# A change to a kernel

A Trainium2 kernel in raw Bass. Each change is traced through the code before it is run; then its result is given, and at the end why.

## The inputs

The reference program's inputs, by name, type and shape:

~~~text
x: float32 [64, 256, 256]
ctx_768: float32 [64, 77, 192]
L0_xattn_Wq: float32 [256, 512]
L0_xattn_Wk: float32 [192, 512]
L0_xattn_Wv: float32 [192, 512]
L0_xattn_Wo: float32 [512, 256]
L0_xattn_bo: float32 [256]
L0_ffn_sim_matrix: float32 [256, 16]
L0_ffn_gates: float32 [16]
L0_ffn_q_proj: float32 [16, 256, 64]
L0_ffn_k_proj: float32 [16, 256, 64]
L0_ffn_v_proj: float32 [16, 256, 64]
L0_ffn_o_proj: float32 [16, 64, 256]
~~~

## The kernel

This version passes the check below. Parts that the changes do not touch are left out, as marked.

~~~python
import concourse.bass as bass
from concourse import mybir
from concourse.alu_op_type import AluOpType as ALU
from contextlib import ExitStack
F32 = mybir.dt.float32
F32R = mybir.dt.float32r
U32 = mybir.dt.uint32
ACT = mybir.ActivationFunctionType
AX = mybir.AxisListType
def xattn_moe_kernel(nc, x, ctx_in, Wq, Wk, Wv, Wo, bo, sim_matrix, gates, q_proj, k_proj, v_proj, o_proj, out):
    B, T, C = x.shape
    NC, DC = ctx_in.shape[1:]
    P = 128
    NT = T // P
    CC = C // P
    INNER = Wq.shape[1]
    D = 64
# ... lines 18 to 24 stand in the diff
    DK = DC // 2
    RG = 32
    EPS = 1e-5
    TINY = 1e-12
# ... lines 29 to 40 stand in the diff
    def a_at(n, fill):
        return A_FILLS * n + fill + 1
    def b_at(n, fill):
        return B_FILLS * n + fill + 1
    def c_at(n, fill):
        return C_FILLS * n + fill + 1
    def b_read(n, fill):
# ... lines 48 to 55 stand in the diff
        return per_batch * n + which + 1
    def known(n):
        return isinstance(n, int)
# ... lines 59 to 61 left out
    with es:
        def sb(name, shape, dt=F32):
            return es.enter_context(nc.sbuf_tensor(name, shape, dt))
        def split(name, shape):
            return sb(name + "_hi", shape, F32R), sb(name + "_lo", shape, F32R)
        def sem(name):
            return es.enter_context(nc.semaphore(name))
        wq = split("wq", [P, CC, INNER])
        wk = split("wk", [DK, 2, INNER])
        wv = split("wv", [DK, 2, INNER])
        wo = split("wo", [P, HC, C])
        wqkv = split("wqkv", [P, CC, E, QKV])
        wo2 = split("wo2", [P, EP, C])
        wsim = split("wsim", [P, CC, E])
        bo_all = sb("bo_all", [P, C])
        sig = sb("sig", [P, E])
# ... lines 78 to 87 stand in the diff
        x2a = sb("x2a", [P, NT, C])
        x2b = sb("x2b", [P, NT, C])
        x2n = sb("x2n", [P, NT, C])
# ... lines 91 to 94 left out
        rn = sb("rn", [P, 3, NT])
        ct = sb("ct", [NC, DC])
# ... lines 97 to 110 stand in the diff
        z = sb("z", [P, NT, E])
        top = sb("top", [P, NT, 8])
# ... lines 113 to 120 left out
        w = sb("w", [P, NT, E])
        w_sum = sb("w_sum", [P, 2, NT])
        rw = sb("rw", [P, NT, E])
        rw_c = sb("rw_c", [P, NT, 2 * RG])
# ... lines 125 to 136 stand in the diff
        y = mix[:, EP - NT:EP, :]
        banks_a = [es.enter_context(nc.psum_tensor(f"bank_a{k}", [P, 512], F32)) for k in range(A_BANKS)]
        banks_b = [es.enter_context(nc.psum_tensor(f"bank_b{k}", [P, 512], F32)) for k in range(B_BANKS)]
        banks_c = [es.enter_context(nc.psum_tensor(f"bank_c{k}", [P, 512], F32)) for k in range(C_BANKS)]
        def bank_a(fill):
            return banks_a[fill % A_BANKS]
        def bank_b(fill):
            return banks_b[fill % B_BANKS]
        def bank_c(fill):
            return banks_c[fill % C_BANKS]
        a_fill, a_hi, a_evac = sem("a_fill"), sem("a_hi"), sem("a_evac")
        b_fill, b_hi, b_evac = sem("b_fill"), sem("b_hi"), sem("b_evac")
        c_fill, c_hi, c_evac = sem("c_fill"), sem("c_hi"), sem("c_evac")
        x_in, ct_in, y_out = sem("x_in"), sem("ct_in"), sem("y_out")
        ln_stats = [sem(f"ln_stats{k}") for k in (1, 2)]
        ln_var = [sem(f"ln_var{k}") for k in (1, 2)]
        ln_pow = [sem(f"ln_pow{k}") for k in (1, 2)]
# ... lines 154 to 165 stand in the diff
        pad_done = sem("pad_done")
        passed = sem("passed")
# ... lines 168 to 173 stand in the diff
        SP_COLS = EP * T // 2
        stage = [mix[:, k * EP // 2:(k + 1) * EP // 2, :].rearrange("p a b -> p (a b)") for k in range(2)]
        E4 = E // 4
# ... lines 177 to 182 left out
        def chunked_piece(dst, src, n):
            rows, cols = src.shape[0], src.shape[2]
# ... lines 185 to 240 left out
        def _(pe):
            def product(dst, lhs, rhs, start=True, stop=True):
                nc.tensor.matmul(dst, lhs[1], rhs[0], start=start, stop=False)
                nc.tensor.matmul(dst, lhs[0], rhs[1], start=False, stop=False)
                return nc.tensor.matmul(dst, lhs[0], rhs[0], start=False, stop=stop)
            def part(pair, *at_):
                return [t[at_] for t in pair]
            def ring_a(n, fill):
                if not (known(n) and n == 0 and fill < A_BANKS):
                    pe.wait_ge(a_evac, a_at(n, fill - A_BANKS))
            def ring_b(n, fill):
                if not (known(n) and n == 0 and fill < B_BANKS):
                    if fill >= B_BANKS:
                        pe.wait_ge(b_evac, b_read(n, fill - B_BANKS))
                    else:
                        pe.wait_ge(b_evac, b_read(n - 1, fill - B_BANKS + B_FILLS))
            def ring_c(n, fill):
                if not (known(n) and n == 0 and fill < C_BANKS):
                    if fill >= C_BANKS:
                        pe.wait_ge(c_evac, c_read(n, fill - C_BANKS))
                    else:
                        pe.wait_ge(c_evac, c_read(n - 1, fill - C_BANKS + C_FILLS))
# ... lines 263 to 265 left out
            def a_xT(n):
                ring_a(n, A_XT)
                pe.wait_ge(ln_done[0], at(NT, n, NT - 1))
                for cc in range(CC):
                    for t in range(NT):
                        last = nc.tensor.transpose(bank_a(A_XT)[:, cc * T + t * P:cc * T + (t + 1) * P],
                                                   xn[:, t, cc * P:(cc + 1) * P], ident[:, :])
                last.then_inc(a_fill, 1)
            def a_cT(n):
                ring_a(n, A_CT)
                pe.wait_ge(ct_in, 16 * (n + 1))
                for k in range(2):
                    last = nc.tensor.transpose(bank_a(A_CT)[0:DK, k * P:k * P + NC], ct[:, k * DK:(k + 1) * DK],
                                               ident[0:NC, 0:NC])
                last.then_inc(a_fill, 1)
            def a_q(n, j):
                fill = A_Q + j
                ring_a(n, fill)
                weights(n, W_Q)
                pe.wait_ge(a_evac, a_at(n, A_XT))
                for k in range(2):
                    hc = 2 * j + k
                    for cc in range(CC):
                        last = product(bank_a(fill)[:, k * T:(k + 1) * T],
                                       part(wq, slice(None), cc, slice(hc * P, (hc + 1) * P)),
                                       part(xT, slice(None), cc, slice(None)), cc == 0, cc == CC - 1)
                last.then_inc(a_fill, 1)
            def a_k(n):
# ... lines 294 to 357 stand in the diff
                ring_b(n, B_XT)
                pe.wait_ge(ln_done[1], at(NT, n, NT - 1))
                for cc in range(CC):
                    for t in range(NT):
                        last = nc.tensor.transpose(bank_b(B_XT)[:, cc * T + t * P:cc * T + (t + 1) * P],
                                                   x2n[:, t, cc * P:(cc + 1) * P], ident[:, :])
                last.then_inc(b_fill, 1)
            def b_route(n):
# ... lines 366 to 393 left out
            def c_s(n):
                ring_c(n, C_S)
                pe.wait_ge(c_evac, c_read(n, C_QK))
                for t in range(NT):
                    keys = (t + 1) * P
                    last = product(bank_c(C_S)[:, t * P:t * P + keys], part(qkT, slice(None), 0, slice(t * P, (t + 1) * P)),
                                   part(qkT, slice(None), 1, slice(0, keys)))
                last.then_inc(c_fill, 1)
            def c_pT(n):
                ring_c(n, C_PT)
                pe.wait_ge(p2_ready, at(NT, n, NT - 1))
# ... lines 405 to 434 stand in the diff
                last.then_inc(c_fill, 1)
            def c_y(n):
                ring_c(n, C_Y)
                weights(n, W_O2)
                for t in range(NT):
                    for ep in range(EP):
                        if t == 0 and ep % 2 == 0:
                            pe.wait_ge(mix_lo, at(4, n, ep // 2))
                        last = product(bank_c(C_Y)[:, t * C:(t + 1) * C],
# ... lines 444 to 453 left out
            def step(i):
                h, a, b, c = i + 1, i, i - 1, i - 2
                def do_a(fn, *k):
                    if on(a):
                        fn(a, *k)
                def do_b(*js):
                    for j in js:
                        if on(b):
                            b_qkv(b, j)
# ... lines 463 to 487 stand in the diff
                do_b(3)
# ... lines 489 to 510 stand in the diff
                do_b(13)
                if on(h):
# ... lines 513 to 523 left out
        def _(act):
# ... lines 525 to 530 left out
            def a_part(n, fill, dst, src):
                act.wait_ge(a_fill, a_at(n, fill))
                nc.scalar.activation(dst, src, copy).then_inc(a_hi, 1)
            def a_xT(n):
                a_part(n, A_XT, xT[0][:, :, :].rearrange("p a b -> p (a b)"), bank_a(A_XT)[:, :])
            def a_cT(n):
                if known(n) and n == 0:
                    act.wait_ge(pad_done, 2)
                src = bank_a(A_CT)[0:DK, 0:2 * P].rearrange("p (a b) -> p a b", a=2)
                a_part(n, A_CT, cT[0][:, :, 0:NC], src[:, :, 0:NC])
# ... lines 541 to 560 stand in the diff
            def b_exp(n):
                act.wait_ge(g_ready, at(1, n, 0))
                nc.scalar.activation(w[:, :, :], g[:, :, :], ACT.Exp).then_inc(e_ready, 1)
            def c_part(n, fill, dst, src):
                act.wait_ge(c_fill, c_at(n, fill))
                nc.scalar.activation(dst, src, copy).then_inc(c_hi, 1)
            def c_qk(n):
                c_part(n, C_QK, qkT[0][:, :, :].rearrange("p a b -> p (a b)"), bank_c(C_QK)[0:D, :])
            def c_exp(n):
                for t in range(NT):
# ... lines 571 to 583 stand in the diff
            def step(i):
                h, a, b, c = i + 1, i, i - 1, i - 2
# ... lines 586 to 614 stand in the diff
            for i in range(-1, 3):
                step(i)
# ... lines 617 to 621 left out
        def _(dve):
            V = nc.vector
            V.memset(expo[:, 0:NT], -0.5).then_inc(consts, 1)
# ... lines 625 to 634 stand in the diff
            V.tensor_copy(sim_n[:, :], bank_b(B_ROUTE)[:, 0:E]).then_inc(sim_norm, 1)
            dve.wait_ge(sim_norm, 3)
            V.tensor_scalar(sim_n[:, :], sim_n[:, :], TINY, None, ALU.max).then_inc(sim_norm, 1)
            dve.wait_ge(sim_norm, 4)
            V.reciprocal(sim_n[:, :], sim_n[:, :]).then_inc(sim_step, 1)
# ... lines 640 to 668 left out
            def ln_b(k, n, src, dst):
                dve.wait_ge(ln_pow[k], at(1, n, 0))
                for t in range(NT):
                    V.tensor_scalar(dst[:, t, :], src[:, t, :], mv[k][:, t, 0:1], pow_out[k][:, 0, t:t + 1],
                                    ALU.subtract, ALU.mult).then_inc(ln_done[k], 1)
            def ln1_a(n):
                dve.wait_ge(x_in, 16 * (n + 1))
                ln_a(0, n, xt)
            def ln1_b(n):
                if not (known(n) and n == 0):
                    dve.wait_ge(a_fill, a_at(n - 1, A_XT))
                ln_b(0, n, xt, xn)
            def ln2_a(n):
                dve.wait_ge(a_evac, a_at(n, A_Y))
                ln_a(1, n, x2a)
            def ln2_b(n):
                if not (known(n) and n == 0):
                    dve.wait_ge(b_fill, b_at(n - 1, B_XT))
                ln_b(1, n, x2a, x2n)
                V.tensor_tensor(rn[:, 0, :], pow_out[1][:, 0, :], pow_out[1][:, 1, :], ALU.mult).then_inc(rn_step, 1)
# ... lines 689 to 692 left out
            def a_part(n, fill, pair, src):
                dve.wait_ge(a_hi, a_hi_at(n, fill))
                V.tensor_tensor(pair[1], src, pair[0].bitcast(F32), ALU.subtract).then_inc(a_evac, 1)
            def flat(pair, *at_):
                return [t[at_].rearrange("p a b -> p (a b)") for t in pair]
            def a_xT(n):
                a_part(n, A_XT, flat(xT, slice(None), slice(None), slice(None)), bank_a(A_XT)[:, :])
            def a_cT(n):
                src = bank_a(A_CT)[0:DK, 0:2 * P].rearrange("p (a b) -> p a b", a=2)
# ... lines 702 to 729 stand in the diff
                if not (known(n) and n == 0):
                    dve.wait_ge(x2_moved, at(1, n - 1, 0))
                V.tensor_tensor(x2a[:, :, :].rearrange("p a b -> p (a b)"), bank_a(A_Y)[:, :],
                                xb[:, :, :].rearrange("p a b -> p (a b)"), ALU.add).then_inc(a_evac, 1)
# ... lines 734 to 737 left out
            def b_route(n):
# ... lines 739 to 777 left out
            def c_part(n, fill, which, pair, src):
                dve.wait_ge(c_hi, at(3, n, which))
                V.tensor_tensor(pair[1], src, pair[0].bitcast(F32), ALU.subtract).then_inc(c_evac, 1)
            def c_qk(n):
                c_part(n, C_QK, 0, flat(qkT, slice(None), slice(None), slice(None)), bank_c(C_QK)[0:D, :])
            def c_s(n):
                dve.wait_ge(c_fill, c_at(n, C_S))
                apart(dve)
                for t in range(NT):
                    keys = slice(t * P, t * P + (t + 1) * P)
                    V.tensor_tensor_reduce(out=p2[:, keys], in0=bank_c(C_S)[:, keys], in1=causal[:, T - (t + 1) * P:T],
# ... lines 789 to 812 stand in the diff
                                aT2[:, :].unsqueeze(1).to_broadcast([P, 2, T]), ALU.mult).then_inc(c_evac, 1)
            def c_y(n):
                dve.wait_ge(c_fill, c_at(n, C_Y))
                dve.wait_ge(x2_moved, at(1, n, 0))
                V.tensor_tensor(y[:, :, :].rearrange("p a b -> p (a b)"), bank_c(C_Y)[:, :],
                                x2b[:, :, :].rearrange("p a b -> p (a b)"), ALU.add).then_inc(c_evac, 1)
            def step(i):
                h, a, b, c = i + 1, i, i - 1, i - 2
# ... lines 821 to 877 stand in the diff
            for i in range(-1, 3):
# ... lines 879 to 884 left out
        def _(pool):
            G = nc.gpsimd
# ... lines 887 to 911 left out
            def ln_pow_step(k, n):
                pool.wait_ge(ln_var[k], at(k + 1, n, k))
                m = (k + 1) * NT
                src = pow_in[k][:, :, :].rearrange("p a b -> p (a b)")[:, 0:m]
                dst = pow_out[k][:, :, :].rearrange("p a b -> p (a b)")[:, 0:m]
# ... lines 917 to 920 left out
                G.tensor_tensor(dst, src, expo[:, 0:m], ALU.pow).then_inc(ln_pow[k], 1)
            def a_xb(n):
                pool.wait_ge(x_in, 16 * (n + 1))
                if known(n) and n == 0:
                    pool.wait_ge(small_in, 48)
                else:
                    pool.wait_ge(a_evac, a_at(n - 1, A_Y))
                G.tensor_tensor(xb[:, :, :], xt[:, :, :], bo_all[:, :].unsqueeze(1).to_broadcast([P, NT, C]),
                                ALU.add).then_inc(xb_ready, 1)
            def x2_move(n):
                pool.wait_ge(a_evac, a_at(n, A_Y))
                if not (known(n) and n == 0):
                    pool.wait_ge(c_evac, c_read(n - 1, C_Y))
                apart(pool)
                G.tensor_copy(x2b[:, :, :], x2a[:, :, :]).then_inc(x2_moved, 1)
            def b_route(n):
                pool.wait_ge(idx_ready, at(3, n, 2))
                apart(pool)
                G.tensor_scalar(z_top[:, :], top[:, :, 0], 0.0, None, ALU.max).then_inc(pool_step, 1)
                G.tensor_scalar(idle[:, :], top[:, :, 0], 0.0, None, ALU.is_le).then_inc(pool_step, 1)
# ... lines 941 to 957 left out
            def b_rw(n):
                pool.wait_ge(w_sum_ready, at(2, n, 1))
                if not (known(n) and n == 0):
                    pool.wait_ge(rw_c_ready, at(2, n - 1, 1))
                G.tensor_tensor(rw[:, :, :], w[:, :, :], w_sum[:, 1, :].unsqueeze(2).to_broadcast([P, NT, E]),
                                ALU.mult).then_inc(rw_ready, 1)
# ... lines 964 to 970 stand in the diff
            def b_sum(n, t):
                pool.wait_ge(b_evac, b_read(n, B_QKV + (t + 1) * EP - 1))
                if not (known(n) and n == 0):
                    pool.wait_ge(v2_ready, at(2, n - 1, 1))
                    pool.wait_ge(c_fill, c_at(n - 1, C_QK))
                G.tensor_tensor(qkv[:, t, :], acc[:, t, 0, :], acc[:, t, 1, :], ALU.add).then_inc(qkv_ready, 1)
            def c_v(n):
                pool.wait_ge(qkv_ready, at(NT, n, NT - 1))
# ... lines 979 to 987 stand in the diff
                                mixs[0].bitcast(F32)[:, 2 * j:2 * j + 2, :], ALU.subtract).then_inc(mix_lo, 1)
            def step(i):
                h, a, b, c = i + 1, i, i - 1, i - 2
                def do(n, fn, *k):
                    if on(n):
                        fn(n, *k)
# ... lines 994 to 1001 stand in the diff
                do(b, b_sum, 0)
# ... lines 1003 to 1031 left out
~~~

## The check

Each version is built for the chip and then run in the instruction-level simulator with its race detector on. The run must end, and the outputs must be finite and agree with the reference within bounds. A version can fail by a data race, a semaphore race, a deadlock, NaN or inf, wrong values, a read of memory that it has not written, or a refusal by the build. The simulator fills memory that was never written with NaN and refuses most reads of bytes that still belong to an earlier tile. The race detector takes semaphore waits and drains, with what follows from them, as order. Queue order serves between TensorE's matmuls and transposes, except in the row-tile case below; on another engine it does not order a compute instruction's write after an earlier compute instruction's read, whatever the distance. It also counts as data races, when nothing orders them, two engines on one PSUM bank and 32-partition quadrant, reads included; two matmuls from different row tiles of one tiling mode into one bank and quadrant; and two Pool instructions in which different Q7 cores both read or both write the same 16 partitions, the cores being counted from each operand's start partition. A wait on an engine's compute instruction covers its earlier compute instructions. Most reads of SBUF or PSUM bytes last written under another tensor's name are refused, padding included.

## Change 1, to the kernel above

~~~diff
--- before.py
+++ after.py
@@ -18,7 +18,6 @@
     H = INNER // D
     HC = INNER // P
     NCE = NC + NC % 2
-    DV = D + 2
     E = sim_matrix.shape[1]
     QKV = 3 * D
     EP = E // 2
@@ -29,12 +28,12 @@
     SCALE = D ** -0.5
     MASKED = -1e30
     BIG = 3e38
-    A_XT, A_CT, A_Q, A_K, A_V, A_S, A_AT, A_Y = 0, 1, 2, 4, 5, 6, 18, 20
-    A_PT, A_PV = (10, 11, 14, 15), (12, 13, 16, 17)
-    A_FILLS, A_BANKS = 21, 3
+    A_XT, A_CT, A_Q, A_K, A_V, A_KT, A_S, A_Y = 0, 1, 2, 4, 5, 6, 7, 17
+    A_PT, A_PV = (11, 12, 14, 15), (13, 16)
+    A_FILLS, A_BANKS = 18, 3
     B_XT, B_ROUTE, B_QKV = 0, 1, 2
     B_FILLS, B_BANKS = B_QKV + NT * EP, 3
-    C_QK, C_S, C_PT, C_PV, C_AT, C_RW, C_Y = 0, 1, 2, 3, 4, 5, 9
+    C_QK, C_S, C_RT, C_PT, C_PV, C_RW, C_Y = 0, 1, 2, 3, 4, 5, 9
     C_FILLS, C_BANKS = 10, 2
     assert A_FILLS % A_BANKS == 0 and B_FILLS % B_BANKS == 0 and C_FILLS % C_BANKS == 0
     HB = H // 2
@@ -48,8 +47,8 @@
         return (B_QKV + 2 * NT * EP) * n + (fill + 1 if fill < B_QKV else 2 * fill)
     def c_read(n, fill):
         return (C_FILLS + 1) * n + fill + (1 if fill < C_S else 2)
-    A_HI = {A_XT: 0, A_CT: 1, A_Q: 2, A_Q + 1: 3, A_K: 4, A_V: 5, A_PT[0]: 6, A_PT[1]: 7, A_PT[2]: 8,
-            A_PT[3]: 9, A_AT: 10, A_AT + 1: 11}
+    A_HI = {fill: k for k, fill in enumerate((A_XT, A_CT, A_Q, A_Q + 1, A_K, A_V, A_KT, A_PT[0], A_PT[1], A_PV[0],
+                                              A_PT[2], A_PT[3], A_PV[1]))}
     def a_hi_at(n, fill):
         return len(A_HI) * n + A_HI[fill] + 1
     def at(per_batch, n, which):
@@ -78,10 +77,7 @@
         ident = sb("ident", [P, P])
         causal = sb("causal", [P, T])
         expo = sb("expo", [P, 2 * NT])
-        iota_i = sb("iota_i", [P, E], mybir.dt.int32)
         iota = sb("iota", [P, E])
-        sim_n = sb("sim_n", [P, E])
-        half_e = sb("half_e", [P, E])
         xt = sb("xt", [P, NT, C])
         xb = sb("xb", [P, NT, C])
         xn = sb("xn", [P, NT, C])
@@ -97,14 +93,13 @@
         xT = split("xT", [P, CC, T])
         cT = split("cT", [DK, 2, NCE])
         qT = split("qT", [P, HC, T])
-        kT = split("kT", [P, HC, NCE])
-        v = split("v", [NC, H, DV])
+        kT = split("kT", [P, HC, 2, NCE])
+        v = split("v", [NC, HC, 3, D])
         s_max = sb("s_max", [P, 2 * NT, HB])
         probs = sb("probs", [P, NT, H, NC])
-        pT = split("pT", [NC, H, P])
-        r_sum = sb("r_sum", [P, 2 * NT, HB])
-        attn = sb("attn", [P, NT, HC, 2, D])
-        aT = split("aT", [P, NT, HC, P])
+        pT = split("pT", [NC, HB, T])
+        p_sum = sb("p_sum", [P, 2, 2, NT, HB])
+        aT = split("aT", [P, HC, T])
         x2T = split("x2T", [P, CC, T])
         rwT = sb("rwT", [2 * RG, T], F32R)
         sel = sb("sel", [2 * RG, EP, P], F32R)
@@ -125,12 +120,11 @@
         acc = sb("acc", [P, NT, 2, QKV])
         qkv = sb("qkv", [P, NT, QKV])
         qkT = split("qkT", [D, 2, T])
-        v2 = split("v2", [P, NT, D])
+        v2 = split("v2", [P, NT, 2, D])
         m2 = sb("m2", [P, NT])
         p2 = sb("p2", [P, P + T])
         p2_sum = sb("p2_sum", [P, 2, NT])
         p2T = split("p2T", [P, 3, P])
-        attn2 = sb("attn2", [P, NT, 2, D])
         aT2 = sb("aT2", [P, T])
         mix = sb("mix", [P, EP, T])
         mixs = split("mixs", [P, EP, T])
@@ -154,12 +148,12 @@
         ln_done = [sem(f"ln_done{k}") for k in (1, 2)]
         rn_step = sem("rn_step")
         xb_ready, x2_moved = sem("xb_ready"), sem("x2_moved")
-        s_max_ready, p_ready, r_sum_ready = sem("s_max_ready"), sem("p_ready"), sem("r_sum_ready")
+        s_max_ready, p_exp, p_sum_ready, p_ready = sem("s_max_ready"), sem("p_exp"), sem("p_sum_ready"), sem("p_ready")
         top_ready, idx_ready = sem("top_ready"), sem("idx_ready")
         pool_step = sem("pool_step")
         g_ready, e_ready, w_ready, w_sum_ready = sem("g_ready"), sem("e_ready"), sem("w_ready"), sem("w_sum_ready")
         rw_ready, rw_c_ready, qkv_ready, v2_ready = sem("rw_ready"), sem("rw_c_ready"), sem("qkv_ready"), sem("v2_ready")
-        p2_ready, r2_ready, aT2_ready = sem("p2_ready"), sem("r2_ready"), sem("aT2_ready")
+        p2_exp, p2_sum_ready, p2_ready = sem("p2_exp"), sem("p2_sum_ready"), sem("p2_ready")
         mix_hi, mix_lo = sem("mix_hi"), sem("mix_lo")
         consts, wt_in, wt_hi, wt_ready = sem("consts"), [sem("wt_in0"), sem("wt_in1")], sem("wt_hi"), sem("wt_ready")
         small_in, sig_step, sim_step, sim_norm = sem("small_in"), sem("sig_step"), sem("sim_step"), sem("sim_norm")
@@ -168,6 +162,9 @@
         setup = acc[:, :, :, :].rearrange("p a b c -> p (a b c)")
         ones = setup[:, 0:P]
         sim_raw, sim_sq = [setup[:, P + k * CC * E:P + (k + 1) * CC * E].rearrange("p (a b) -> p a b", a=CC) for k in range(2)]
+        sim_n, half_e, iota_i = [setup[:, P + (2 * CC + k) * E:P + (2 * CC + k + 1) * E] for k in range(3)]
+        iota_i = iota_i.bitcast(mybir.dt.int32)
+        k_rows = probs[:, :, :, :].rearrange("p a b c -> p (a b c)")[0:NC, 0:INNER]
         sel_raw = probs[:, :, :, :].rearrange("p a b c -> p (a b c)")[0:2 * RG, 0:EP * P]
         def apart(eng):
             eng.sem_inc(passed, 1)
@@ -294,64 +291,61 @@
                 ring_a(n, A_K)
                 weights(n, W_K)
                 pe.wait_ge(a_evac, a_at(n, A_CT))
-                for hc in range(HC):
-                    dst = bank_a(A_K)[:, hc * NCE:(hc + 1) * NCE]
-                    hs = slice(hc * P, (hc + 1) * P)
-                    for k in range(2):
-                        last = product(dst, part(wk, slice(None), k, hs), part(cT, slice(None), k, slice(None)), k == 0, k == 1)
+                for k in range(2):
+                    last = product(bank_a(A_K)[0:NC, :], part(cT, slice(None), k, slice(0, NC)),
+                                   part(wk, slice(None), k, slice(None)), k == 0, k == 1)
                 last.then_inc(a_fill, 1)
             def a_v(n):
                 ring_a(n, A_V)
                 weights(n, W_V)
-                dst = bank_a(A_V)[0:NC, :]
-                for k in range(2):
-                    last = product(dst, part(cT, slice(None), k, slice(0, NC)), part(wv, slice(None), k, slice(None)),
-                                   k == 0, k == 1)
+                for k in range(2):
+                    last = product(bank_a(A_V)[0:NC, :], part(cT, slice(None), k, slice(0, NC)),
+                                   part(wv, slice(None), k, slice(None)), k == 0, k == 1)
+                last.then_inc(a_fill, 1)
+            def a_kT(n):
+                ring_a(n, A_KT)
+                pe.wait_ge(a_evac, a_at(n, A_K))
+                for hc in range(HC):
+                    last = nc.tensor.transpose(bank_a(A_KT)[:, hc * NCE:hc * NCE + NC], k_rows[:, hc * P:(hc + 1) * P],
+                                               ident[0:NC, 0:NC])
                 last.then_inc(a_fill, 1)
             def a_s(n, j):
-                fill, t = A_S + j, j // 2
+                fill, half, t = A_S + j, j // 2, j % 2
                 ring_a(n, fill)
-                pe.wait_ge(a_evac, a_at(n, A_K))
-                for k in range(HB):
-                    h = 2 * k + j % 2
-                    rows = slice((h % 2) * D, (h % 2 + 1) * D)
-                    last = product(bank_a(fill)[:, k * NCE:(k + 1) * NCE],
-                                   part(qT, rows, h // 2, slice(t * P, (t + 1) * P)), part(kT, rows, h // 2, slice(None)))
+                if known(n) and n == 0:
+                    pe.wait_ge(pad_done, 4)
+                pe.wait_ge(a_evac, a_at(n, A_KT))
+                for k in range(2):
+                    hc = 2 * half + k
+                    last = product(bank_a(fill)[:, k * 2 * NCE:(k + 1) * 2 * NCE],
+                                   part(qT, slice(None), hc, slice(t * P, (t + 1) * P)),
+                                   [w_[:, hc, :, :].rearrange("p a b -> p (a b)") for w_ in kT])
                 last.then_inc(a_fill, 1)
             def a_pT(n, j):
-                fill, t = A_PT[j], j // 2
+                fill, half, t = A_PT[j], j // 2, j % 2
                 ring_a(n, fill)
-                pe.wait_ge(p_ready, at(2 * NT, n, j))
+                pe.wait_ge(p_ready, at(2, n, half))
                 for k in range(HB):
-                    last = nc.tensor.transpose(bank_a(fill)[0:NC, k * P:(k + 1) * P],
-                                               probs[:, t, (j % 2) * HB + k, :], ident[:, :])
+                    last = nc.tensor.transpose(bank_a(fill)[0:NC, k * P:(k + 1) * P], probs[:, t, half * HB + k, :], ident[:, :])
                 last.then_inc(a_fill, 1)
-            def a_pv(n, j):
-                fill, t = A_PV[j], j // 2
+            def a_pv(n, half):
+                fill = A_PV[half]
                 ring_a(n, fill)
-                if known(n) and n == 0:
-                    pe.wait_ge(pad_done, 3)
-                pe.wait_ge(a_evac, a_at(n, A_PT[j]))
-                for k in range(HB):
-                    h = 2 * k + j % 2
-                    last = product(bank_a(fill)[:, k * DV:(k + 1) * DV],
-                                   part(pT, slice(None), (j % 2) * HB + k, slice(None)), part(v, slice(None), h, slice(None)))
-                last.then_inc(a_fill, 1)
-            def a_aT(n, t):
-                fill = A_AT + t
-                ring_a(n, fill)
-                pe.wait_ge(a_evac, a_at(n, A_PV[2 * t + 1]))
-                for hc in range(HC):
-                    last = nc.tensor.transpose(bank_a(fill)[:, hc * P:(hc + 1) * P],
-                                               attn[:, t, hc, :, :].rearrange("p a b -> p (a b)"), ident[:, :])
+                pe.wait_ge(a_evac, a_at(n, A_PT[2 * half + 1]))
+                for k in range(2):
+                    hc = 2 * half + k
+                    for odd in range(2):
+                        last = product(bank_a(fill)[:, k * T:(k + 1) * T],
+                                       [w_[:, hc, odd:odd + 2, :].rearrange("p a b -> p (a b)") for w_ in v],
+                                       part(pT, slice(None), 2 * k + odd, slice(None)), odd == 0, odd == 1)
                 last.then_inc(a_fill, 1)
             def a_y(n):
                 ring_a(n, A_Y)
                 weights(n, W_O)
-                pe.wait_ge(a_evac, a_at(n, A_AT + 1))
+                pe.wait_ge(a_evac, a_at(n, A_PV[1]))
                 for t in range(NT):
                     for hc in range(HC):
-                        last = product(bank_a(A_Y)[:, t * C:(t + 1) * C], part(aT, slice(None), t, hc, slice(None)),
+                        last = product(bank_a(A_Y)[:, t * C:(t + 1) * C], part(aT, slice(None), hc, slice(t * P, (t + 1) * P)),
                                        part(wo, slice(None), hc, slice(None)), hc == 0, hc == HC - 1)
                 last.then_inc(a_fill, 1)
             def b_xT(n):
@@ -405,30 +399,24 @@
                 for k in range(3):
                     last = nc.tensor.transpose(bank_c(C_PT)[:, k * P:(k + 1) * P], p2[:, k * P:(k + 1) * P], ident[:, :])
                 last.then_inc(c_fill, 1)
+            def c_rT(n):
+                ring_c(n, C_RT)
+                pe.wait_ge(rw_c_ready, at(2, n, 1))
+                apart(pe)
+                for t in range(NT):
+                    last = nc.tensor.transpose(bank_c(C_RT)[0:2 * RG, t * P:(t + 1) * P], rw_c[:, t, :], ident[:, :])
+                last.then_inc(c_fill, 1)
             def c_pv(n):
                 ring_c(n, C_PV)
                 pe.wait_ge(c_evac, c_read(n, C_PT))
                 pe.wait_ge(v2_ready, at(2, n, 1))
-                product(bank_c(C_PV)[:, 0:D], part(p2T, slice(None), 0, slice(None)), part(v2, slice(None), 0, slice(None)))
-                product(bank_c(C_PV)[:, D:2 * D], part(p2T, slice(None), 1, slice(None)),
-                        part(v2, slice(None), 0, slice(None)), True, False)
-                product(bank_c(C_PV)[:, D:2 * D], part(p2T, slice(None), 2, slice(None)),
-                        part(v2, slice(None), 1, slice(None)), False, True).then_inc(c_fill, 1)
-            def c_aT(n):
-                ring_c(n, C_AT)
-                pe.wait_ge(rw_c_ready, at(2, n, 1))
-                apart(pe)
-                for t in range(NT):
-                    nc.tensor.transpose(bank_c(C_AT)[0:2 * RG, T + t * P:T + (t + 1) * P], rw_c[:, t, :], ident[:, :])
-                pe.wait_ge(c_evac, c_read(n, C_PV))
-                for t in range(NT):
-                    last = nc.tensor.transpose(bank_c(C_AT)[:, t * P:(t + 1) * P],
-                                               attn2[:, t, :, :].rearrange("p a b -> p (a b)"), ident[:, :])
-                last.then_inc(c_fill, 1)
+                vs = [[w_[:, t, :, :].rearrange("p a b -> p (a b)") for w_ in v2] for t in range(NT)]
+                product(bank_c(C_PV)[:, 0:T], vs[0], [w_[:, 0:2, :].rearrange("p a b -> p (a b)") for w_ in p2T], True, False)
+                product(bank_c(C_PV)[:, P:T], vs[1], part(p2T, slice(None), 2, slice(None)), False, True).then_inc(c_fill, 1)
             def c_rw(n, j):
                 fill = C_RW + j
                 ring_c(n, fill)
-                pe.wait_ge(c_evac, c_read(n, C_AT))
+                pe.wait_ge(c_evac, c_read(n, C_RT))
                 for k in range(2):
                     last = nc.tensor.matmul(bank_c(fill)[:, k * T:(k + 1) * T], sel[:, 2 * j + k, :], rwT[:, :],
                                             start=True, stop=True)
@@ -463,25 +451,26 @@
                 def do_c(fn, *k):
                     if on(c):
                         fn(c, *k)
+                do_a(a_q, 0)
                 do_c(c_qk)
-                do_a(a_q, 0)
-                do_c(c_s)
+                do_a(a_q, 1)
                 if on(b):
                     b_route(b)
-                do_a(a_q, 1)
+                do_c(c_s)
                 do_a(a_k)
+                do_a(a_v)
+                do_c(c_rT)
+                do_a(a_kT)
                 do_c(c_pT)
-                do_a(a_v)
-                do_c(c_pv)
                 do_a(a_s, 0)
                 do_a(a_s, 1)
-                do_c(c_aT)
+                do_c(c_pv)
                 do_b(0)
+                do_a(a_s, 2)
                 do_c(c_rw, 0)
-                do_a(a_s, 2)
                 do_b(1)
+                do_a(a_s, 3)
                 do_c(c_rw, 1)
-                do_a(a_s, 3)
                 do_b(2)
                 do_c(c_rw, 2)
                 do_a(a_pT, 0)
@@ -489,22 +478,17 @@
                 do_c(c_rw, 3)
                 do_a(a_pT, 1)
                 do_b(4)
+                do_a(a_pv, 0)
                 do_b(5)
-                do_a(a_pv, 0)
-                do_a(a_pv, 1)
                 do_a(a_pT, 2)
                 do_b(6)
                 do_a(a_pT, 3)
                 do_b(7)
                 do_c(c_y)
-                do_a(a_pv, 2)
-                do_a(a_pv, 3)
-                do_b(8)
-                do_a(a_aT, 0)
-                do_b(9)
-                do_a(a_aT, 1)
+                do_a(a_pv, 1)
+                do_b(8, 9)
+                do_a(a_y)
                 do_b(10, 11)
-                do_a(a_y)
                 do_b(12)
                 if on(h):
                     a_xT(h)
@@ -541,20 +525,29 @@
             def a_q(n, j):
                 a_part(n, A_Q + j, qT[0][:, 2 * j:2 * j + 2, :].rearrange("p a b -> p (a b)"), bank_a(A_Q + j)[:, :])
             def a_k(n):
-                a_part(n, A_K, kT[0][:, :, :].rearrange("p a b -> p (a b)"), bank_a(A_K)[:, 0:HC * NCE])
+                act.wait_ge(a_fill, a_at(n, A_K))
+                nc.scalar.activation(k_rows, bank_a(A_K)[0:NC, :], copy).then_inc(a_evac, 1)
             def a_v(n):
                 if known(n) and n == 0:
-                    act.wait_ge(pad_done, 3)
-                a_part(n, A_V, v[0][:, :, 0:D], bank_a(A_V)[0:NC, :].rearrange("p (a b) -> p a b", a=H))
+                    act.wait_ge(pad_done, 4)
+                a_part(n, A_V, v[0][:, :, 0:3:2, :], bank_a(A_V)[0:NC, :].rearrange("p (a b c) -> p a b c", a=HC, b=2))
+            def a_kT(n):
+                act.wait_ge(a_fill, a_at(n, A_KT))
+                for k in range(2):
+                    rows = slice(k * D, (k + 1) * D)
+                    src = bank_a(A_KT)[rows, 0:HC * NCE].rearrange("p (a b) -> p a b", a=HC)[:, :, 0:NC]
+                    last = nc.scalar.activation(kT[0][rows, :, k, 0:NC], src, copy)
+                last.then_inc(a_hi, 1)
             def a_exp(n, j):
+                half, t = j // 2, j % 2
                 act.wait_ge(a_evac, a_at(n, A_S + j))
-                hs = slice((j % 2) * HB, (j % 2 + 1) * HB)
-                nc.scalar.activation(probs[:, j // 2, hs, :], probs[:, j // 2, hs, :], ACT.Exp,
-                                     scale=SCALE).then_inc(p_ready, 1)
+                nc.scalar.activation(probs[:, t, half * HB:(half + 1) * HB, :], probs[:, t, half * HB:(half + 1) * HB, :],
+                                     ACT.Exp, scale=SCALE).then_inc(p_exp, 1)
             def a_pT(n, j):
-                a_part(n, A_PT[j], pT[0][:, (j % 2) * HB:(j % 2 + 1) * HB, :].rearrange("p a b -> p (a b)"), bank_a(A_PT[j])[0:NC, :])
-            def a_aT(n, t):
-                a_part(n, A_AT + t, aT[0][:, t, :, :].rearrange("p a b -> p (a b)"), bank_a(A_AT + t)[:, :])
+                t = j % 2
+                a_part(n, A_PT[j], pT[0][:, :, t * P:(t + 1) * P], bank_a(A_PT[j])[0:NC, :].rearrange("p (a b) -> p a b", a=HB))
+            def a_pv(n, half):
+                a_part(n, A_PV[half], aT[0][:, 2 * half:2 * half + 2, :].rearrange("p a b -> p (a b)"), bank_a(A_PV[half])[:, :])
             def b_xT(n):
                 act.wait_ge(b_fill, b_at(n, B_XT))
                 nc.scalar.activation(x2T[0][:, :, :].rearrange("p a b -> p (a b)"), bank_b(B_XT)[:, :], copy).then_inc(b_hi, 1)
@@ -571,13 +564,14 @@
                     keys = slice(t * P, t * P + (t + 1) * P)
                     act.wait_ge(c_evac, c_read(n, C_S) - NT + 1 + t)
                     nc.scalar.activation(p2[:, keys], p2[:, keys], ACT.Exp, bias=m2[:, t:t + 1], scale=-1.0,
-                                         accum_out=p2_sum[:, 0, t:t + 1]).then_inc(p2_ready, 1)
+                                         accum_out=p2_sum[:, 0, t:t + 1]).then_inc(p2_exp, 1)
             def c_pT(n):
                 c_part(n, C_PT, p2T[0][:, :, :].rearrange("p a b -> p (a b)"), bank_c(C_PT)[:, 0:3 * P])
-            def c_aT(n):
-                act.wait_ge(c_fill, c_at(n, C_AT))
-                nc.scalar.activation(aT2[:, :], bank_c(C_AT)[:, 0:T], copy).then_inc(aT2_ready, 1)
-                nc.scalar.activation(rwT[:, :], bank_c(C_AT)[0:2 * RG, T:2 * T], copy).then_inc(c_hi, 1)
+            def c_rT(n):
+                c_part(n, C_RT, rwT[:, :], bank_c(C_RT)[0:2 * RG, 0:T])
+            def c_pv(n):
+                act.wait_ge(c_fill, c_at(n, C_PV))
+                nc.scalar.activation(aT2[:, :], bank_c(C_PV)[:, 0:T], copy).then_inc(c_evac, 1)
             def c_mix(n, j):
                 act.wait_ge(c_evac, c_read(n, C_RW + j))
                 nc.scalar.activation(mixs[0][:, 2 * j:2 * j + 2, :], mix[:, 2 * j:2 * j + 2, :], copy).then_inc(mix_hi, 1)
@@ -586,29 +580,31 @@
                 def do(n, fn, *k):
                     if on(n):
                         fn(n, *k)
+                do(a, a_q, 0)
                 do(c, c_qk)
-                do(a, a_q, 0)
+                do(a, a_q, 1)
                 do(c, c_exp)
-                do(a, a_q, 1)
                 do(b, b_exp)
                 do(a, a_k)
+                do(a, a_v)
+                do(c, c_rT)
+                do(a, a_kT)
                 do(c, c_pT)
-                do(a, a_v)
                 do(a, a_exp, 0)
                 do(a, a_exp, 1)
-                do(c, c_aT)
+                do(c, c_pv)
+                do(a, a_exp, 2)
                 do(c, c_mix, 0)
-                do(a, a_exp, 2)
+                do(a, a_exp, 3)
                 do(c, c_mix, 1)
-                do(a, a_exp, 3)
                 do(a, a_pT, 0)
                 do(c, c_mix, 2)
                 do(a, a_pT, 1)
                 do(c, c_mix, 3)
+                do(a, a_pv, 0)
                 do(a, a_pT, 2)
                 do(a, a_pT, 3)
-                do(a, a_aT, 0)
-                do(a, a_aT, 1)
+                do(a, a_pv, 1)
                 do(h, a_xT)
                 do(h, a_cT)
                 do(a, b_xT)
@@ -625,10 +621,10 @@
             V.memset(expo[:, NT:2 * NT], 0.5).then_inc(consts, 1)
             V.memset(ones[:, :], 1.0).then_inc(consts, 1)
             for k in range(2):
-                V.memset(cT[k].bitcast(F32)[:, :, NC:NCE], 0.0)
-                V.memset(v[k].bitcast(F32)[:, :, D:DV], 0.0).then_inc(pad_done, 1)
-            dve.wait_ge(pad_done, 2)
-            V.memset(v[0].bitcast(F32)[:, :, D:D + 1], 1.0).then_inc(pad_done, 1)
+                V.memset(cT[k].bitcast(F32)[:, :, NC:NCE], 0.0).then_inc(pad_done, 1)
+            for k in range(2):
+                V.memset(v[k].bitcast(F32)[:, :, :, :], 0.0)
+                V.memset(kT[k].bitcast(F32)[:, :, :, :], 0.0).then_inc(pad_done, 1)
             dve.wait_ge(small_in, 48)
             V.tensor_tensor(sim_sq[:, :, :], sim_raw[:, :, :], sim_raw[:, :, :], ALU.mult).then_inc(sim_step, 1)
             dve.wait_ge(sim_norm, 1)
@@ -702,28 +698,36 @@
                 a_part(n, A_CT, [t[:, :, 0:NC] for t in cT], src[:, :, 0:NC])
             def a_q(n, j):
                 a_part(n, A_Q + j, flat(qT, slice(None), slice(2 * j, 2 * j + 2), slice(None)), bank_a(A_Q + j)[:, :])
-            def a_k(n):
-                a_part(n, A_K, flat(kT, slice(None), slice(None), slice(None)), bank_a(A_K)[:, 0:HC * NCE])
             def a_v(n):
-                a_part(n, A_V, [t[:, :, 0:D] for t in v], bank_a(A_V)[0:NC, :].rearrange("p (a b) -> p a b", a=H))
+                a_part(n, A_V, [w_[:, :, 0:3:2, :] for w_ in v],
+                       bank_a(A_V)[0:NC, :].rearrange("p (a b c) -> p a b c", a=HC, b=2))
+            def a_kT(n):
+                dve.wait_ge(a_hi, a_hi_at(n, A_KT))
+                for k in range(2):
+                    rows = slice(k * D, (k + 1) * D)
+                    src = bank_a(A_KT)[rows, 0:HC * NCE].rearrange("p (a b) -> p a b", a=HC)[:, :, 0:NC]
+                    last = V.tensor_tensor(kT[1][rows, :, k, 0:NC], src, kT[0].bitcast(F32)[rows, :, k, 0:NC], ALU.subtract)
+                last.then_inc(a_evac, 1)
             def a_s(n, j):
+                half, t = j // 2, j % 2
                 src = bank_a(A_S + j)[:, 0:HB * NCE].rearrange("p (a b) -> p a b", a=HB)[:, :, 0:NC]
                 dve.wait_ge(a_fill, a_at(n, A_S + j))
                 V.tensor_reduce(s_max[:, j, :], src, AX.X, ALU.max).then_inc(s_max_ready, 1)
                 dve.wait_ge(s_max_ready, at(2 * NT, n, j))
-                V.tensor_tensor(probs[:, j // 2, (j % 2) * HB:(j % 2 + 1) * HB, :], src,
+                V.tensor_tensor(probs[:, t, half * HB:(half + 1) * HB, :], src,
                                 s_max[:, j, :].unsqueeze(2).to_broadcast([P, HB, NC]), ALU.subtract).then_inc(a_evac, 1)
+            def a_psum(n, half):
+                dve.wait_ge(p_exp, at(2 * NT, n, 2 * half + 1))
+                V.tensor_reduce(p_sum[:, half, 0, :, :], probs[:, :, half * HB:(half + 1) * HB, :], AX.X,
+                                ALU.add).then_inc(p_sum_ready, 1)
+                dve.wait_ge(p_sum_ready, at(4, n, 2 * half))
+                V.reciprocal(p_sum[:, half, 1, :, :], p_sum[:, half, 0, :, :]).then_inc(p_sum_ready, 1)
             def a_pT(n, j):
-                a_part(n, A_PT[j], flat(pT, slice(None), slice((j % 2) * HB, (j % 2 + 1) * HB), slice(None)), bank_a(A_PT[j])[0:NC, :])
-            def a_pv(n, j):
-                src = bank_a(A_PV[j])[:, 0:HB * DV].rearrange("p (a b) -> p a b", a=HB)
-                dve.wait_ge(a_fill, a_at(n, A_PV[j]))
-                V.reciprocal(r_sum[:, j, :], src[:, :, D]).then_inc(r_sum_ready, 1)
-                dve.wait_ge(r_sum_ready, at(2 * NT, n, j))
-                V.tensor_tensor(attn[:, j // 2, :, j % 2, :], src[:, :, 0:D],
-                                r_sum[:, j, :].unsqueeze(2).to_broadcast([P, HB, D]), ALU.mult).then_inc(a_evac, 1)
-            def a_aT(n, t):
-                a_part(n, A_AT + t, flat(aT, slice(None), t, slice(None), slice(None)), bank_a(A_AT + t)[:, :])
+                t = j % 2
+                a_part(n, A_PT[j], [w_[:, :, t * P:(t + 1) * P] for w_ in pT],
+                       bank_a(A_PT[j])[0:NC, :].rearrange("p (a b) -> p a b", a=HB))
+            def a_pv(n, half):
+                a_part(n, A_PV[half], flat(aT, slice(None), slice(2 * half, 2 * half + 2), slice(None)), bank_a(A_PV[half])[:, :])
             def a_y(n):
                 dve.wait_ge(a_fill, a_at(n, A_Y))
                 dve.wait_ge(xb_ready, at(1, n, 0))
@@ -789,24 +793,22 @@
                                            scale=-SCALE, scalar=BIG, op0=ALU.add, op1=ALU.min,
                                            accum_out=m2[:, t:t + 1]).then_inc(c_evac, 1)
             def c_pT(n):
-                c_part(n, C_PT, 1, flat(p2T, slice(None), slice(None), slice(None)), bank_c(C_PT)[:, 0:3 * P])
-            def c_pv(n):
-                dve.wait_ge(p2_ready, at(NT, n, NT - 1))
-                V.reciprocal(p2_sum[:, 1, :], p2_sum[:, 0, :]).then_inc(r2_ready, 1)
-                dve.wait_ge(c_fill, c_at(n, C_PV))
-                dve.wait_ge(r2_ready, at(2, n, 0))
-                V.tensor_scalar(attn2[:, 0, :, :], bank_c(C_PV)[:, 0:D].unsqueeze(1).to_broadcast([P, 2, D]),
-                                p2_sum[:, 1, 0:1], None, ALU.mult).then_inc(r2_ready, 1)
-                V.tensor_scalar(attn2[:, 1, :, :], bank_c(C_PV)[:, D:2 * D].unsqueeze(1).to_broadcast([P, 2, D]),
-                                p2_sum[:, 1, 1:2], None, ALU.mult).then_inc(c_evac, 1)
-            def c_aT(n):
+                c_part(n, C_PT, 2, flat(p2T, slice(None), slice(None), slice(None)), bank_c(C_PT)[:, 0:3 * P])
+            def c_p(n):
+                dve.wait_ge(p2_exp, at(NT, n, NT - 1))
+                V.reciprocal(p2_sum[:, 1, :], p2_sum[:, 0, :]).then_inc(p2_sum_ready, 1)
+                dve.wait_ge(p2_sum_ready, at(1, n, 0))
+                for t in range(NT):
+                    keys = slice(t * P, t * P + (t + 1) * P)
+                    V.tensor_scalar(p2[:, keys], p2[:, keys], p2_sum[:, 1, t:t + 1], None, ALU.mult).then_inc(p2_ready, 1)
+            def c_rT(n):
                 rows = slice(RG, 2 * RG)
-                dve.wait_ge(c_hi, at(3, n, 2))
-                V.tensor_tensor(rwT[rows, :], bank_c(C_AT)[rows, T:2 * T], rwT.bitcast(F32)[rows, :],
+                dve.wait_ge(c_hi, at(3, n, 1))
+                V.tensor_tensor(rwT[rows, :], bank_c(C_RT)[rows, 0:T], rwT.bitcast(F32)[rows, :],
                                 ALU.subtract).then_inc(c_evac, 1)
             def c_mix(n, j):
                 dve.wait_ge(c_fill, c_at(n, C_RW + j))
-                dve.wait_ge(aT2_ready, at(1, n, 0))
+                dve.wait_ge(c_evac, c_read(n, C_PV))
                 if j == 3 and not (known(n) and n == 0):
                     dve.wait_ge(y_out, 16 * n)
                 V.tensor_tensor(mix[:, 2 * j:2 * j + 2, :], bank_c(C_RW + j)[:, :].rearrange("p (a b) -> p a b", a=2),
@@ -821,57 +823,55 @@
                 def do(n, fn, *k):
                     if on(n):
                         fn(n, *k)
+                do(a, a_q, 0)
                 do(c, c_qk)
-                do(a, a_q, 0)
+                do(a, a_q, 1)
+                do(b, b_route)
                 do(c, c_s)
-                do(b, b_route)
-                do(a, a_q, 1)
-                do(a, a_k)
+                do(a, a_v)
+                do(c, c_rT)
+                do(c, c_p)
+                do(b, b_wsum)
+                do(a, a_kT)
                 do(c, c_pT)
-                do(b, b_wsum)
-                do(a, a_v)
-                do(c, c_pv)
                 do(a, a_s, 0)
                 do(a, a_s, 1)
-                do(c, c_aT)
                 do(b, b_qkv, 0)
+                do(a, a_psum, 0)
+                do(a, a_s, 2)
                 do(c, c_mix, 0)
-                do(a, a_s, 2)
                 do(b, b_qkv, 1)
+                do(a, a_s, 3)
                 do(c, c_mix, 1)
-                do(a, a_s, 3)
                 do(b, b_qkv, 2)
+                do(a, a_psum, 1)
+                do(c, c_mix, 2)
                 do(a, a_pT, 0)
-                do(c, c_mix, 2)
                 do(b, b_qkv, 3)
+                do(c, c_mix, 3)
                 do(a, a_pT, 1)
-                do(c, c_mix, 3)
                 do(b, b_qkv, 4)
+                do(a, a_pv, 0)
                 do(b, b_qkv, 5)
-                do(a, a_pv, 0)
-                do(a, a_pv, 1)
-                do(h, ln1_a)
                 do(a, a_pT, 2)
                 do(b, b_qkv, 6)
+                do(h, ln1_a)
                 do(a, a_pT, 3)
                 do(b, b_qkv, 7)
                 do(h, ln1_b)
                 do(c, c_y)
-                do(a, a_pv, 2)
-                do(a, a_pv, 3)
+                do(a, a_pv, 1)
                 do(b, b_qkv, 8)
-                do(a, a_aT, 0)
                 do(b, b_qkv, 9)
-                do(a, a_aT, 1)
+                do(a, a_y)
+                do(a, ln2_a)
                 do(b, b_qkv, 10)
                 do(b, b_qkv, 11)
-                do(a, a_y)
-                do(a, ln2_a)
                 do(b, b_qkv, 12)
+                do(a, ln2_b)
                 do(h, a_xT)
                 do(b, b_qkv, 13)
                 do(h, a_cT)
-                do(a, ln2_b)
                 do(b, b_qkv, 14)
                 do(b, b_qkv, 15)
                 do(a, b_xT)
@@ -964,7 +964,7 @@
             def b_rw_copy(n):
                 pool.wait_ge(rw_ready, at(1, n, 0))
                 if not (known(n) and n == 0):
-                    pool.wait_ge(c_fill, c_at(n - 1, C_AT))
+                    pool.wait_ge(c_fill, c_at(n - 1, C_RT))
                 apart(pool)
                 for k in range(2):
                     G.tensor_copy(rw_c[:, :, k * RG:k * RG + E], rw[:, :, :]).then_inc(rw_c_ready, 1)
@@ -979,9 +979,15 @@
                 if not (known(n) and n == 0):
                     pool.wait_ge(c_fill, c_at(n - 1, C_PV))
                 apart(pool)
-                G.tensor_copy(v2[0][:, :, :], qkv[:, :, 2 * D:QKV]).then_inc(v2_ready, 1)
+                v_in = qkv[:, :, 2 * D:QKV].unsqueeze(2).to_broadcast([P, NT, 2, D])
+                G.tensor_copy(v2[0][:, :, :, :], v_in).then_inc(v2_ready, 1)
                 pool.wait_ge(v2_ready, at(2, n, 0))
-                G.tensor_tensor(v2[1][:, :, :], qkv[:, :, 2 * D:QKV], v2[0].bitcast(F32)[:, :, :], ALU.subtract).then_inc(v2_ready, 1)
+                G.tensor_tensor(v2[1][:, :, :, :], v_in, v2[0].bitcast(F32)[:, :, :, :], ALU.subtract).then_inc(v2_ready, 1)
+            def a_p(n, half):
+                pool.wait_ge(p_sum_ready, at(4, n, 2 * half + 1))
+                part = probs[:, :, half * HB:(half + 1) * HB, :]
+                G.tensor_tensor(part, part, p_sum[:, half, 1, :, :].unsqueeze(3).to_broadcast([P, NT, HB, NC]),
+                                ALU.mult).then_inc(p_ready, 1)
             def c_mix(n, j):
                 pool.wait_ge(mix_hi, at(4, n, j))
                 G.tensor_tensor(mixs[1][:, 2 * j:2 * j + 2, :], mix[:, 2 * j:2 * j + 2, :],
@@ -994,8 +1000,12 @@
                 do(c, c_v)
                 do(b, b_route)
                 do(b, b_rw)
-                for j in range(4):
-                    do(c, c_mix, j)
+                do(a, a_p, 0)
+                do(c, c_mix, 0)
+                do(c, c_mix, 1)
+                do(a, a_p, 1)
+                do(c, c_mix, 2)
+                do(c, c_mix, 3)
                 do(b, b_rw_copy)
                 if on(h):
                     ln_pow_step(0, h)
~~~

### Trace

1. Hunks in order.
- Constants: DV goes. A fills are renumbered 0..17 with 3 banks, adding A_KT=6, A_S=7..10, A_PT=(11,12,14,15), A_PV=(13,16), A_Y=17. C_RT=2, C_PT=3 and C_PV=4 replace the old order.
- A_HI becomes an enumeration of 13 fills.
- Buffers: kT, v, pT, aT and v2 are reshaped, and p_sum is new. attn, attn2 and r_sum go. iota_i, sim_n and half_e move into `setup` (acc), and k_rows is laid over probs.
- Semaphores: p_exp, p_sum_ready, p2_exp and p2_sum_ready are new.
- PE: a_k produces k in rows, a_kT transposes it, a_s uses a block-diagonal kT, a_pv writes aT directly, c_rT is new and c_pv is transposed. The step order changes.
- ACT: a_k copies to k_rows and increments a_evac. a_kT, a_pv, c_rT and c_pv are added.
- DVE: the pad memsets change, a_k is removed, and a_kT, a_psum, c_p and c_rT are added.
- Pool: v2 is duplicated, and a_p normalises probs.

2. Sizes in setup. fills C_RW..C_Y with two expert pairs each give EP=8 and E=16. The 4·HB heads and `2 * half + k` indexing give HC=4 and H=8. acc has NT·2·QKV = 2·2·192 = 768 columns. The new slices end at 128 + (2·CC+3)·16, which is 240 for CC=2, so they fit. The setup writers of half_e and iota_i are in omitted lines, and the setup writers of these slices are not judged.

3. Are the zeros of kT and v in place before their neighbours are written? The memsets give pad_done 1 and 2 for cT, and 3 and 4 for v with kT. ACT a_cT waits for 2. ACT a_v waits for 4 and stands before ACT a_kT. PE a_s waits for 4 as well. The line `act.wait_ge(pad_done, 4)` closes this.

4. Block layout of v: the slots are [even, 0, odd]. `odd:odd+2` gives [even, 0] for odd=0 and [0, odd] for odd=1, so each head lands on its own 64 output rows and the other half adds zero. In a_s, rows 0..63 of kT hold only column block 0 and rows 64..127 only block 1, which gives separate scores per head. The mathematics holds.

5. k_rows over probs. ACT a_k(n) waits for a_fill of A_K(n), which PE issues after the a_pT transposes of n-1 in its own order. DVE a_s writes probs after waiting for a_fill of A_S, later than the a_kT transposes that read k_rows. Both directions are closed by a_fill waits, for n ≥ 1 and within a batch.

6. a_fill counts at n=0: PE issues xT 1, cT 2, q0 3, q1 4, k 5, v 6, kT 7, s0 8. The step order a_q 0, a_q 1, a_k, a_v, a_kT, a_s agrees with the fill numbers, and each has one increment.

7. a_evac counts at n=0: xT 1, cT 2, q0 3, q1 4 (DVE), k 5 (ACT), v 6, kT 7 (DVE). Can ACT's increment come early? On a_evac, PE a_k waits only for `a_at(n, A_CT)` = 2 and its ring value, also 2. At i=0 neither b nor c runs, so ACT goes a_q 0, a_q 1, a_k with no printed wait on DVE. ACT's increment may therefore arrive before DVE's q0. PE a_v takes bank 5%3=2, the bank of A_Q, and waits for a_evac ≥ 3. That value can be 2 plus ACT's increment, with DVE still reading bank 2. The omitted `weights` body would have to order it after DVE's a_q to help, and the printed DVE step has no weight work. This is a possible semaphore and bank race. With b on, b_exp waits for g_ready before a_k, whose producer is not printed.

8. a_hi counts. The table reads A_XT 0, A_CT 1, A_Q 2, A_Q+1 3, A_K 4, A_V 5, A_KT 6, A_PT[0] 7, and so on, 13 entries. `a_hi_at` adds 1, so A_V needs 6, A_KT needs 7 and A_PT[0] needs 8. Who increments for A_K? ACT a_k now ends in `nc.scalar.activation(k_rows, ...).then_inc(a_evac, 1)`, and it no longer goes through a_part. No printed a_hi increment belongs to A_K. A batch therefore makes 12 increments: xT, cT, q0, q1, v, kT, four pT, two pv.

9. Running n=0: ACT a_xT 1, a_cT 2, a_q 0 3, a_q 1 4, a_k none, a_v 5. DVE waits: xT 1, cT 2, q0 3 and q1 4 all pass. DVE a_v waits for a_hi ≥ 6 while a_hi is 5.

10. Can something raise it to 6? PE a_kT waits for ring value a_evac ≥ 4 and for `a_at(n, A_K)` = 5. a_evac is 5 from xT, cT, q0, q1 and ACT's k, so PE transposes and ACT a_kT raises a_hi to 6. DVE a_v then passes, on the wrong increment, and a_evac becomes 6.

11. DVE a_kT waits for a_hi ≥ 7. c and b are off at i=0, so it comes next. The seventh increment would be ACT a_pT(0). Before it ACT must run a_exp 0, which waits for `a_at(n, A_S)` = 8 on a_evac, and a_evac is 6. PE a_s 0 waits for `a_at(n, A_KT)` = 7, which only DVE a_kT supplies. The cycle is DVE a_kT → ACT a_pT(0) → a_exp 0 → DVE a_s 0, which stands behind DVE a_kT on the same queue. ACT a_xT(1), the next batch's producer, stands behind a_exp too. Nothing releases it.

12. Does another engine touch a_hi? PE and Pool printed code only wait on or ignore it. The omitted lines are not named as using it, and the c_hi chain is separate: rT 1 and pT 2 match `c_part(n, C_PT, 2, ...)` and `at(3, n, 1)`.

13. c_evac from ACT for C_PV: PE c_pv first waits for the C_PT read, and DVE c_mix waits for `c_read(n, C_PV)` before its own increment. These are ordered. Pool a_p waits for the reciprocal, and its p_ready counts 1 and 2 match `at(2, n, half)`.

14. Weighing: the missing a_hi increment stops the first batch on every schedule. The a_evac mix of step 7 is the other fault; it depends on ACT overtaking DVE and on how the detector reports unordered increments, and it could be named first. The certain fault is the hang, so the forecast is that DVE stays at a_hi ≥ 7 with ACT and PE waiting behind it.

Verdict before the run: it deadlocks (chance of passing: 2 in 100).

### Result

The version failed with a semaphore race.

~~~text
SemaphoreRace: Activation (I-2814) increments semaphore 102:a_evac from 4 to 5 and is not ordered after PE (I-227)'s wait for it >= 3, which can be met by DVE (I-3313) (incremented it to 3) and also by this update: on hardware the wait may pass after either.
~~~

## Trying a fix

Step 7 found this: ACT `a_k` raises `a_evac` from 4 to 5, unordered after PE's wait for 3, which DVE's increment to 3 should meet. ACT must wait for `A_Q + 1`. Step 8's missing `a_hi` increment also needs mending, by dropping `A_K` from `A_HI`.

~~~diff
--- before.py
+++ after.py
@@ -48,5 +48,5 @@
     def c_read(n, fill):
         return (C_FILLS + 1) * n + fill + (1 if fill < C_S else 2)
-    A_HI = {fill: k for k, fill in enumerate((A_XT, A_CT, A_Q, A_Q + 1, A_K, A_V, A_KT, A_PT[0], A_PT[1], A_PV[0],
+    A_HI = {fill: k for k, fill in enumerate((A_XT, A_CT, A_Q, A_Q + 1, A_V, A_KT, A_PT[0], A_PT[1], A_PV[0],
                                               A_PT[2], A_PT[3], A_PV[1]))}
     def a_hi_at(n, fill):
@@ -527,4 +527,5 @@
             def a_k(n):
                 act.wait_ge(a_fill, a_at(n, A_K))
+                act.wait_ge(a_evac, a_at(n, A_Q + 1))
                 nc.scalar.activation(k_rows, bank_a(A_K)[0:NC, :], copy).then_inc(a_evac, 1)
             def a_v(n):
~~~

ACT's increment to 5 now follows DVE's four, and DVE's sixth follows ACT's `a_v`, so every `a_evac` count has one meaning. `A_HI` has twelve entries for twelve increments in ACT's order. DVE reaches `A_Q + 1` without needing ACT's `a_k`, so the new wait closes no printed cycle. The risk left is a second fault hidden so far, in the setup views or other left-out lines; the printed chains were recounted and agree. Chance of passing: 83 in 100.

The patched version passed the check.

The pass confirms both edits together: ACT's increment on `a_evac` is now ordered, and the first batch ends. Neither edit was run alone, and the patched version was not run on a chip. The wait cures the fault rather than quieting the check. It gives up an overlap in batch 0: ACT's `a_k` can no longer copy before DVE's subtraction for `A_Q + 1`. ACT's `c_pv` needed no such wait.

## Why change 1 failed

The deciding rule comes from the check's order of waits: an increment that a wait did not count is safe when it is ordered after that wait, or after the increments that the wait counted. ACT's `a_k` had neither. Before the change DVE's `a_k` made this increment, so all of batch 0's increments up to it came from one engine in queue order.

The second fault has its own rule: a table that turns fills into counts may list a fill only if that fill makes an increment. This follows from `a_hi_at`. Before the change `a_k` went through `a_part` and raised `a_hi`.

A chip could be harmed. Unless the left-out body of `weights` holds PE back, the early pass in batch 0 lets PE write bank 5 % 3 = 2, which is A_Q's bank, while DVE reads it. The Trainium skill's page "PSUM — Partial Sum Buffer" says such a meeting raises a collision error and mostly returns wrong data to readers. Not run.

The trace in hindsight. Step 7 found the fault, down to the ring value 3 and bank 2. Step 14 ranked it behind the hang, and the verdict of a deadlock was wrong. It wrote that the mix "depends on ACT overtaking DVE and on how the detector reports unordered increments, and it could be named first". The first condition does not hold for the detector, which asks only whether the increment is ordered; step 7 had already found no printed line that orders it.

Step 10 also settled the sequence: `a_evac` reaches 5 only through ACT's increment, and the DVE stall of step 11 comes after that. The race is therefore met first on every schedule.

The hang of steps 8 to 11 recounts correctly, but no run showed it, since the race was reported first. The patched version does not have it, because A_K is dropped from `A_HI`.

Step 2 has a slip that does not bear on the fault: `HB = H // 2` gives 2·HB heads, not 4·HB. Its H=8 stands.

To carry over. When a change moves one increment of a shared counting semaphore to another engine, check, for each wait on that semaphore that does not count the moved increment, that this increment is ordered after the wait or after the increments the wait counts. If neither holds, rank the race ahead of a hang that lies beyond that increment and that wait.
